# Moving the transposed row maxima of the attention loop to another PSUM bank, with the waits that guarded the old place

A Trainium2 kernel in raw Bass, reviewed for correctness before it was run.

## The reference

~~~python
import numpy as np
import jax
import jax.numpy as jnp
def _softmax(x, axis=-1):
    return jax.nn.softmax(x, axis=axis)
def _gelu(x):
    return jax.nn.gelu(x, approximate=True)
def _silu(x):
    return jax.nn.silu(x)
def _sigmoid(x):
    return jax.nn.sigmoid(x)
def _layernorm(x, axis=-1, eps=1e-05):
    m = jnp.mean(x, axis=axis, keepdims=True)
    v = jnp.var(x, axis=axis, keepdims=True)
    return (x - m) / jnp.sqrt(v + eps)
def _scatter_add(tgt, idx, src, axis=0):
    return tgt.at[idx].add(src)
def _segment_sum(src, seg, n):
    return jax.ops.segment_sum(src, seg, n)
kernel_name = 'mk_flamingo_gated_d1_seqx_r8_6bb5d5'
def setup_inputs(seed: int=0):
    np.random.seed(seed)
    _w = jnp.asarray
    def _rec_inputs():
        import jax
        import jax.numpy as jnp
        _rk = jax.random.key(seed)
        x = -1.394e-06 + 0.9999 * jax.random.normal(jax.random.fold_in(_rk, 1), (64, 128, 128), jnp.float32)
        _lenS = 128 - jax.random.randint(jax.random.fold_in(_rk, 7), (64,), 0, max(1, 128 // 4) + 1, jnp.int32)
        _lenS2 = 77 - jax.random.randint(jax.random.fold_in(_rk, 8), (64,), 0, max(1, 77 // 4) + 1, jnp.int32)
        _ctx_1024P = jax.random.normal(jax.random.fold_in(_rk, 11), (64, 16, 128), jnp.float32)
        _ctx_1024c = jax.random.dirichlet(jax.random.fold_in(_rk, 511), 0.3 * jnp.ones((16,), jnp.float32), (64, 77))
        _ctx_1024t = jnp.einsum('bsk,bkd->bsd', _ctx_1024c, _ctx_1024P)
        _ctx_1024t = _ctx_1024t * jax.lax.rsqrt(jnp.mean(jnp.square(_ctx_1024t)) + 1e-12) * 0.953939
        ctx_1024 = -0.000292821 + 1.00034 * (_ctx_1024t + 0.3 * jax.random.normal(jax.random.fold_in(_rk, 611), (64, 77, 128), jnp.float32))
        _validS = jnp.arange(128)[None, :] < _lenS[:, None]
        _validS2 = jnp.arange(77)[None, :] < _lenS2[:, None]
        _causal = jnp.tril(jnp.ones((128, 128), dtype=bool))
        mask_1x1xSxS2_ik0 = jnp.where(jnp.broadcast_to(_validS2[0:1, None, None, :], (1, 1, 128, 77)), 0, 1).astype(jnp.int32)
        _g = jax.random.normal(jax.random.fold_in(_rk, 9001), (2, 1), jnp.float32)
        _g = jnp.sign(_g) * jnp.maximum(jnp.abs(_g), 1.0) + (_g == 0) * 1.0
        g_xattn = _g[0]
        g_ffn = _g[1]
        return (x, ctx_1024, mask_1x1xSxS2_ik0, g_xattn, g_ffn)
    x, ctx_1024, mask_1x1xSxS2_ik0, g_xattn, g_ffn = _rec_inputs()
    def _L0_xattn_setup():
        import jax, jax.numpy as jnp
        import numpy as np
        from math import sqrt
        HEADS = 16
        D_MODEL = 128
        HEAD_DIM = D_MODEL // HEADS
        B, SEQ = (2, 256)
        key = jax.random.key(seed)
        ks = jax.random.split(key, 8)
        k = jax.random.normal(ks[0], (B, SEQ, D_MODEL), dtype=jnp.float32)
        q = jax.random.normal(ks[1], (B, SEQ, D_MODEL), dtype=jnp.float32)
        v = jax.random.normal(ks[2], (B, SEQ, D_MODEL), dtype=jnp.float32)
        mask = jnp.tril(jnp.ones((SEQ, SEQ), dtype=jnp.int32))[None, None, :, :]
        s = 1.0 / sqrt(HEAD_DIM)
        Wq = jax.random.normal(ks[3], (HEAD_DIM, HEAD_DIM), dtype=jnp.float32) * s
        Wk = jax.random.normal(ks[4], (HEAD_DIM, HEAD_DIM), dtype=jnp.float32) * s
        Wv = jax.random.normal(ks[5], (HEAD_DIM, HEAD_DIM), dtype=jnp.float32) * s
        Wo = jax.random.normal(ks[6], (D_MODEL, D_MODEL), dtype=jnp.float32) * (1.0 / sqrt(D_MODEL))
        bo = jax.random.normal(ks[7], (D_MODEL,), dtype=jnp.float32) * 0.01
        return {'key': k, 'query': q, 'value': v, 'mask': mask, 'Wq': Wq, 'Wk': Wk, 'Wv': Wv, 'Wo': Wo, 'bo': bo}
    _L0_xattn_all = _L0_xattn_setup()
    _L0_xattn_in = {k: v for k, v in _L0_xattn_all.items() if k in ('Wq', 'Wk', 'Wv', 'Wo', 'bo')}
    del _L0_xattn_all
    def _L0_ffn_setup():
        import jax, jax.numpy as jnp
        import numpy as np
        D_MODEL = 128
        EXPERT_DIM = 256
        N_EXPERTS = 8
        LN_EPS = 1e-05
        def _bit_quant(W):
            scale = jnp.clip(jnp.mean(jnp.abs(W), axis=-1, keepdims=True), 1e-05, None)
            w_q = jnp.clip(jnp.round(W / scale), -1.0, 1.0) * scale
            return W + jax.lax.stop_gradient(w_q - W)
        key = jax.random.key(seed)
        ks = jax.random.split(key, 7)
        x = jax.random.normal(ks[0], (4, 256, D_MODEL), dtype=jnp.float32)
        shared_w1 = jax.random.normal(ks[1], (EXPERT_DIM, D_MODEL), dtype=jnp.float32) / np.sqrt(EXPERT_DIM)
        shared_w2 = jax.random.normal(ks[2], (D_MODEL, EXPERT_DIM), dtype=jnp.float32) / np.sqrt(D_MODEL)
        expert_w1 = jax.random.normal(ks[3], (N_EXPERTS, EXPERT_DIM, D_MODEL), dtype=jnp.float32) / np.sqrt(EXPERT_DIM)
        expert_w2 = jax.random.normal(ks[4], (N_EXPERTS, D_MODEL, EXPERT_DIM), dtype=jnp.float32) / np.sqrt(D_MODEL)
        router_w = 0.02 * jax.random.normal(ks[5], (N_EXPERTS, D_MODEL), dtype=jnp.float32)
        ln_gamma = jnp.ones((D_MODEL,), dtype=jnp.float32)
        ln_beta = jnp.zeros((D_MODEL,), dtype=jnp.float32)
        return {'x': x, 'shared_w1': shared_w1, 'shared_w2': shared_w2, 'expert_w1': expert_w1, 'expert_w2': expert_w2, 'router_w': router_w, 'ln_gamma': ln_gamma, 'ln_beta': ln_beta}
    _L0_ffn_all = _L0_ffn_setup()
    _L0_ffn_in = {k: v for k, v in _L0_ffn_all.items() if k in ('shared_w1', 'shared_w2', 'expert_w1', 'expert_w2', 'router_w', 'ln_gamma', 'ln_beta')}
    del _L0_ffn_all
    return {'x': x, 'ctx_1024': ctx_1024, 'mask_1x1xSxS2_ik0': mask_1x1xSxS2_ik0, 'g_xattn': g_xattn, 'g_ffn': g_ffn, 'L0_xattn_Wq': _L0_xattn_in['Wq'], 'L0_xattn_Wk': _L0_xattn_in['Wk'], 'L0_xattn_Wv': _L0_xattn_in['Wv'], 'L0_xattn_Wo': _L0_xattn_in['Wo'], 'L0_xattn_bo': _L0_xattn_in['bo'], 'L0_ffn_shared_w1': _L0_ffn_in['shared_w1'], 'L0_ffn_shared_w2': _L0_ffn_in['shared_w2'], 'L0_ffn_expert_w1': _L0_ffn_in['expert_w1'], 'L0_ffn_expert_w2': _L0_ffn_in['expert_w2'], 'L0_ffn_router_w': _L0_ffn_in['router_w'], 'L0_ffn_ln_gamma': _L0_ffn_in['ln_gamma'], 'L0_ffn_ln_beta': _L0_ffn_in['ln_beta']}
def reference(x, ctx_1024, mask_1x1xSxS2_ik0, g_xattn, g_ffn, L0_xattn_Wq, L0_xattn_Wk, L0_xattn_Wv, L0_xattn_Wo, L0_xattn_bo, L0_ffn_shared_w1, L0_ffn_shared_w2, L0_ffn_expert_w1, L0_ffn_expert_w2, L0_ffn_router_w, L0_ffn_ln_gamma, L0_ffn_ln_beta):
    import jax
    import jax.numpy as jnp
    def _L0_xattn_ref(key, query, value, mask, Wq, Wk, Wv, Wo, bo):
        import jax, jax.numpy as jnp
        import numpy as np
        from math import sqrt
        HEADS = 16
        D_MODEL = 128
        HEAD_DIM = D_MODEL // HEADS
        B, SEQ = (2, 256)
        b, q_len, d = query.shape
        k_len = key.shape[1]
        hd = d // HEADS
        k = key.reshape(b, k_len, HEADS, hd)
        q = query.reshape(b, q_len, HEADS, hd)
        v = value.reshape(b, k_len, HEADS, hd)
        k = jnp.einsum('bkhd,ed->bkhe', k, Wk)
        q = jnp.einsum('bqhd,ed->bqhe', q, Wq)
        v = jnp.einsum('bvhd,ed->bvhe', v, Wv)
        product = jnp.einsum('bqhd,bkhd->bhqk', q, k)
        product = jnp.where(mask == 0, jnp.float32(-1e+20), product)
        product = product / jnp.float32(sqrt(hd))
        score = jax.nn.softmax(product, axis=-1)
        out = jnp.einsum('bhqv,bvhd->bqhd', score, v).reshape(b, q_len, d)
        out = out @ Wo.T + bo
        return out
    def _L0_ffn_ref(x, shared_w1, shared_w2, expert_w1, expert_w2, router_w, ln_gamma, ln_beta):
        import jax, jax.numpy as jnp
        import numpy as np
        D_MODEL = 128
        EXPERT_DIM = 256
        N_EXPERTS = 8
        LN_EPS = 1e-05
        def _bit_quant(W):
            scale = jnp.clip(jnp.mean(jnp.abs(W), axis=-1, keepdims=True), 1e-05, None)
            w_q = jnp.clip(jnp.round(W / scale), -1.0, 1.0) * scale
            return W + jax.lax.stop_gradient(w_q - W)
        mu = jnp.mean(x, axis=-1, keepdims=True)
        var = jnp.mean(jnp.square(x - mu), axis=-1, keepdims=True)
        h = (x - mu) / jnp.sqrt(var + LN_EPS) * ln_gamma + ln_beta
        sw1, sw2 = (_bit_quant(shared_w1), _bit_quant(shared_w2))
        shared_out = jax.nn.silu(jnp.einsum('btd,fd->btf', h, sw1)) @ sw2.T
        probs = jax.nn.softmax(h @ router_w.T, axis=-1)
        top_prob = jnp.max(probs, axis=-1)
        top_idx = jnp.argmax(probs, axis=-1)
        ew1, ew2 = (_bit_quant(expert_w1), _bit_quant(expert_w2))
        h1 = jax.nn.silu(jnp.einsum('btd,efd->ebtf', h, ew1))
        eo = jnp.einsum('ebtf,edf->ebtd', h1, ew2)
        gate = jax.nn.one_hot(top_idx, N_EXPERTS, dtype=h.dtype) * top_prob[..., None]
        routed_out = jnp.einsum('ebtd,bte->btd', eo, gate)
        return shared_out + routed_out
    x = x + jnp.tanh(g_xattn[0]) * _L0_xattn_ref(ctx_1024, _layernorm(x, axis=-1), ctx_1024, mask_1x1xSxS2_ik0, L0_xattn_Wq, L0_xattn_Wk, L0_xattn_Wv, L0_xattn_Wo, L0_xattn_bo)
    x = x + jnp.tanh(g_ffn[0]) * _L0_ffn_ref(_layernorm(x, axis=-1), L0_ffn_shared_w1, L0_ffn_shared_w2, L0_ffn_expert_w1, L0_ffn_expert_w2, L0_ffn_router_w, L0_ffn_ln_gamma, L0_ffn_ln_beta)
    return x
_drawn_inputs = setup_inputs
def setup_inputs(seed=0):
    import zlib
    import numpy as np
    out = dict(_drawn_inputs(seed))
    spreads = {'L0_ffn_ln_gamma': (1.0, 0.2), 'L0_ffn_ln_beta': (0.0, 0.362)}
    factors = {'L0_xattn_bo': 7.789}
    for name, (base, spread) in spreads.items():
        noise = np.random.default_rng([zlib.crc32(name.encode()), seed]).standard_normal(out[name].shape)
        drawn = base * np.exp(spread * noise) if base else spread * noise
        out[name] = jnp.asarray(drawn.astype(out[name].dtype))
    for name, factor in factors.items():
        out[name] = (out[name] * factor).astype(out[name].dtype)
    return out
~~~

## The kernel before

This version passed the check below.

Parts that the change does not touch are left out, as marked.

~~~python
import numpy as np
import concourse.bass as bass
from concourse import mybir
from contextlib import ExitStack
FP32 = mybir.dt.float32
BF16 = mybir.dt.bfloat16
I32 = mybir.dt.int32
FP32R = mybir.dt.float32r
ALU = mybir.AluOpType
ACT = mybir.ActivationFunctionType
AX = mybir.AxisListType
P = 128
B, SQ, D = 64, 128, 128
SK = 77
H = 16
HD = D // H
GH = 4
G = H // GH
GR = P // G
GK = GH * SK
SP = SK + 1
CH = 3
CR = GH * SP // CH
PIECES = 6
QB = 4
NQ = B // QB
XC = 8
QUANT = 14
E, F = 8, 256
FB = F // P
NE = E + 1
EPS = 1e-5
TOKENS = B * SQ
REGION = TOKENS + P
ROW = D + 4
NT = -(-(TOKENS // P + E - 1) // 12) * 12
LG = 384
RK = LG + 4 * 8
TOT = RK + 4 * 8
PARTS = 3
MR = P - SK
PAYS = 4
SLOTS = 6
NG = NT // 2 // SLOTS
MASKED = -1e20
BANK = 512
def ge(eng, sem, value):
    if not isinstance(value, int) or value > 0:
        eng.wait_ge(sem, value)
def build(nc, A):
    ctx = ExitStack()
    with ctx:
        def sb(name, shape, dt=FP32):
            return ctx.enter_context(nc.sbuf_tensor(name, shape, dt))
        def sem(name):
            return ctx.enter_context(nc.semaphore(name))
        PS = ctx.enter_context(nc.psum_tensor("PS", [P, 8, BANK], FP32))
        X = sb("X", [P, B, ROW])
        ctxq = sb("ctxq", [CR, 2, QB, CH, D])
        own = sb("own", [CR, CH, GR])
        ident = sb("ident", [P, P])
        identb = sb("identb", [P, P], BF16)
        ones = sb("ones", [P, P])
        headsel = sb("headsel", [P, H, HD])
        rowsel = sb("rowsel", [P, GH])
        pairsel = sb("pairsel", [P, G, GH, SP], BF16)
        mask_i = sb("mask_i", [P, SK], I32)
        maskneg = sb("maskneg", [P, GH, SK], BF16)
        maskpad = sb("maskpad", [P, P], BF16)
        seen = sb("seen", [P, 1])
        moving = sb("moving", [P, P], BF16)
        wq8 = sb("wq8", [P, HD])
        wk8 = sb("wk8", [P, HD])
        wv8 = sb("wv8", [P, HD])
        wq_bd = sb("wq_bd", [P, H, HD])
        wk_bd = sb("wk_bd", [P, H, HD])
        wv_bd = sb("wv_bd", [P, H, HD])
        wo_sb = sb("wo_sb", [P, D])
        woT = sb("woT", [P, D])
        MT = sb("MT", [P, P])
        WVO = sb("WVO", [P, D])
        gx = sb("gx", [P, 1])
        gf = sb("gf", [P, 1])
        tgx = sb("tgx", [P, 1])
        tgf = sb("tgf", [P, 1])
        bo = sb("bo", [P, D])
        gamma = sb("gamma", [P, 1])
        beta = sb("beta", [P, 1])
        w1n = sb("w1n", [P, NE, FB, D])
        w2n = sb("w2n", [P, NE, F])
        wabs = sb("wabs", [P, NE, FB])
        half = sb("half", [P, NE, FB])
        nhalf = sb("nhalf", [P, NE, FB])
        wabs2 = sb("wabs2", [P, NE])
        half2 = sb("half2", [P, NE])
        nhalf2 = sb("nhalf2", [P, NE])
        rw = sb("rw", [E, D])
        carrier = sb("carrier", [P, 1])
        RWT = sb("RWT", [P, E])
# ... lines 100 to 117 left out
        nm_rest = sb("nm_rest", [P, H])
        nm3 = sb("nm3", [P, PARTS * H], BF16)
        shared = sb("shared", [P, 2 * G * CH * P])
        PT = shared[0:CR, :].rearrange("p (s g c) -> p s g c", s=2, g=G)
# ... lines 122 to 190 left out
        split_step, nm_split = sem("split_step"), sem("nm_split")
        nmT_psum, moving_ready = sem("nmT_psum"), sem("moving_ready")
        shifted, exp_done = sem("shifted"), sem("exp_done")
        pv_done, o_ready, proj_done, x1_done = sem("pv_done"), sem("o_ready"), sem("proj_done"), sem("x1_done")
# ... lines 195 to 208 left out
        N_W = 8
        FIRST = B // XC
        @block.sync
        def _(sp):
# ... lines 213 to 216 left out
            def load_ctx(q, s):
                ge(sp, vm_ready, QB * (q - 1))
                for i in range(GH):
                    row, end = i * SP, i * SP + SK
# ... lines 221 to 227 left out
            def load_ctxp(q):
                ge(sp, ctxT_psum, q)
                sp.dma_start(ctxp[:], A["ctx"][q * QB:(q + 1) * QB].rearrange("b k d -> k b d")).then_inc(ctxp_in, 16)
            load_x(0)
# ... lines 232 to 257 left out
            def group(g, first=False):
                for k in range(SLOTS):
                    if not first:
                        sp.wait_ge(out_done[k], 32 * g)
                    for a in range(2):
                        row = sp.value_load(tile_row[0:1, bass.ds((g * SLOTS + k) * 2 + a, 1)], min_val=0, max_val=E * REGION)
                        sp.dma_start(tin[:, k, a, :], A["rows"][bass.ds(row, P), :]).then_inc(tile_in[k], 16)
            group(0, True)
            with sp.Fori(0, NG - 1) as gi:
                group(gi + 1)
# ... lines 268 to 270 left out
        def _(pool):
# ... lines 272 to 286 left out
            step(nc.gpsimd.memset(onesb[:], 1.0))
            step(nc.gpsimd.tensor_copy(identb[:], ident[:]))
            step(nc.gpsimd.memset(maskpad[:], 0.0))
            pool.sem_inc(masks_early, 1)
# ... lines 291 to 302 left out
            def expand_keys(b):
                q, j = b // QB, b % QB
                pool.wait_ge(kp_copied, q + 1)
                ge(pool, shifted, 2 * (b - 2 * QB) + 2)
                nc.gpsimd.tensor_tensor(kbd[:, q % 2, j, :, 0:SK], kp[:, j].unsqueeze(1).broadcast_to([P, GH, SK]),
                                        rowsel[:].unsqueeze(2).broadcast_to([P, GH, SK]), ALU.mult).then_inc(kbd_ready, 1)
# ... lines 309 to 312 left out
            step(nc.gpsimd.affine_select(out=pairs, in_=pairs, compare_op=ALU.not_equal, fill=1.0,
                                         base=-MR, pattern=[[0, H], [-1, SK]], channel_multiplier=1))
            for part_ in range(PARTS):
                step(nc.gpsimd.affine_select(out=pairs, in_=pairs, compare_op=ALU.not_equal, fill=1.0,
                                             base=-part_ * H, pattern=[[-1, H], [0, SK]], channel_multiplier=1))
# ... lines 318 to 334 left out
            def make_vm(b):
                q, j = b // QB, b % QB
                if j == 0:
                    pool.wait_ge(ctx_in[q % 2], 16 * PIECES * (q // 2 + 1))
                ge(pool, pv_done, b - 1)
                nc.gpsimd.tensor_tensor(two_heads(vm[:, b % 2], P, GR), two_heads(ctxq[:, q % 2, j], D, GR),
                                        two_heads(own[:], GR, 0), ALU.mult).then_inc(vm_ready, 1)
            def split_max(b):
                pool.wait_ge(max_ready, 2 * b + 2)
                ge(pool, nmT_psum, b)
                nc.gpsimd.tensor_copy(nm3[:, 0:H], nm[:, b % 2]).then_inc(split_step, 1)
                pool.wait_ge(split_step, 3 * b + 1)
                nc.gpsimd.tensor_tensor(nm_rest[:], nm[:, b % 2], nm3[:, 0:H], ALU.subtract).then_inc(split_step, 1)
                pool.wait_ge(split_step, 3 * b + 2)
                nc.gpsimd.tensor_copy(nm3[:, H:2 * H], nm_rest[:]).then_inc(split_step, 1)
                pool.wait_ge(split_step, 3 * b + 3)
                nc.gpsimd.tensor_tensor(nm3[:, 2 * H:3 * H], nm_rest[:], nm3[:, H:2 * H], ALU.subtract).then_inc(nm_split, 1)
            def root(q, part_):
                of = slice(q * QB, (q + 1) * QB)
# ... lines 354 to 406 left out
        def _(dve):
# ... lines 408 to 473 left out
            def take_max(b, u):
                dve.wait_ge(scores_ready, 2 * b + u + 1)
                ge(dve, nm_split, b - 1)
                nc.vector.tensor_reduce(nm[:, b % 2, 2 * u * GH:2 * (u + 1) * GH].rearrange("p (g i) -> p g i", g=2),
                                        PS[:, 0:2, 0:GK].rearrange("p g (i k) -> p g i k", k=SK),
                                        AX.X, ALU.max, negate=True).then_inc(max_ready, 1)
            def normalise(b):
                dve.wait_ge(pv_done, b + 1)
                nc.vector.reciprocal(rinv[:], PS[:, 7, P:2 * P]).then_inc(rinv_done, 1)
                dve.wait_ge(rinv_done, b + 1)
                ge(dve, proj_done, b)
                nc.vector.tensor_tensor(oT[:], PS[:, 7, 0:P], rinv[:], ALU.mult).then_inc(o_ready, 1)
            def residual(b):
# ... lines 487 to 523 left out
            def sum_sizes(e):
                step(nc.vector.tensor_reduce(wabs[:, e], w1n[:, e], AX.X, ALU.add, apply_absolute_value=True))
                step(nc.vector.tensor_reduce(wabs2[:, e:e + 1], w2n[:, e], AX.X, ALU.add, apply_absolute_value=True))
            def thresholds():
                step(nc.vector.tensor_scalar(wabs[:], wabs[:], 1.0 / D, 1e-5, ALU.mult, ALU.max))
# ... lines 529 to 635 left out
            def normalise_tile(g, k):
                n = g * SLOTS + k
                dve.wait_ge(tile_in[k], 32 * (g + 1))
                ge(dve, tileT_psum, n - 1)
                for a in range(2):
                    ins = nc.vector.tensor_scalar(xh[:, k % 2, a], tin[:, k, a, 0:D], tin[:, k, a, D:D + 1],
                                                  tin[:, k, a, D + 1:D + 2], ALU.mult, ALU.add)
                ins.then_inc(xh_ready, 1)
            def split(g, k):
                n = g * SLOTS + k
                s = k % 2
                dve.wait_ge(tileT_copied, n + 1)
                ge(dve, zr_psum, n - 1)
                for part_, (src, to) in enumerate(((hT[:, s], rest[:]), (rest[:], hpart[:, s, 2]))):
                    nc.vector.tensor_copy(hpart[:, s, part_], src).then_inc(h_part, 1)
# ... lines 651 to 669 left out
            def group(g, first=False, last=False):
                for k in range(SLOTS):
# ... lines 672 to 681 left out
                    elif not first:
                        combine(g - 1, SLOTS - 1)
            group(0, first=True)
            with dve.Fori(0, NG - 2) as gi:
                group(gi + 1)
            group(NG - 1, last=True)
            combine(NG - 1, SLOTS - 1)
        @block.scalar
        def _(act):
            for t, name, arrived in ((wq8, "Wq", qk_in), (wk8, "Wk", qk_in), (wv8, "Wv", w_in)):
                w = A[name]
                act.dma_start(t[:], bass.AP(w.tensor, w.offset, [[0, H], [HD, HD], [1, HD]])).then_inc(arrived, 16)
                if name == "Wk":
                    act.dma_start(mask_i[:], A["mask"][0, 0]).then_inc(qk_in, 16)
            act.dma_start(wo_sb[:], A["Wo"][:, :]).then_inc(w_in, 16)
            act.dma_start(gx[:], A["g_x"].unsqueeze(0).broadcast_to([P, 1])).then_inc(w_in, 16)
            act.dma_start(gf[:], A["g_f"].unsqueeze(0).broadcast_to([P, 1])).then_inc(w_in, 16)
            act.dma_start(bo[:], A["bo"].unsqueeze(0).broadcast_to([P, D])).then_inc(w_in, 16)
            act.dma_start(gamma[:], A["gamma"].unsqueeze(1)).then_inc(w_in, 16)
            act.dma_start(beta[:], A["beta"].unsqueeze(1)).then_inc(w_in, 16)
            act.dma_start(rw[:], A["rw"][:, :]).then_inc(w_in, 16)
            def roots_of(of, nth):
                act.wait_ge(var_ready, nth)
                nc.scalar.activation(sd[:, of], ve[:, of], ACT.Sqrt).then_inc(sd_ready, 1)
            roots_of(slice(0, FIRST), 1)
            def normalised(to, b):
                return nc.scalar.activation(to[:, b % QB, :], X[:, b, 0:D], ACT.Identity, bias=nmr[:, b:b + 1], scale=rstd[:, b:b + 1])
            def make_xn(q, pair):
                if q == 2:
                    act.wait_ge(stats_ready, 2)
                if pair == 0:
                    ge(act, xT_psum, q)
                normalised(xn, QB * q + 2 * pair)
                ins = normalised(xn, QB * q + 2 * pair + 1)
                if pair == 1:
                    ins.then_inc(xn_ready, 1)
            def make_h(q, pair):
                if pair == 0:
                    act.wait_ge(root_step, 10 * q + 10)
                    ge(act, hT_psum, q)
                for b in (QB * q + 2 * pair, QB * q + 2 * pair + 1):
                    ins = nc.scalar.activation(hx[:, b % QB, :], X[:, b, 0:D], ACT.Identity, bias=X[:, b, D + 1:D + 2], scale=X[:, b, D:D + 1])
                if pair == 1:
                    ins.then_inc(h_ready, 1)
            def copy_h(q):
                act.wait_ge(hT_psum, q + 1)
                nc.scalar.activation(hq[:], PS[:, 6, :], ACT.Identity,
                                     bias=beta[:], scale=gamma[:]).then_inc(hT_copied, 1)
            def copy_xT(q):
                act.wait_ge(xT_psum, q + 1)
                ge(act, shifted, 2 * QB * (q - 1))
                nc.scalar.copy(xT[:, q % 2], PS[:, 6, :]).then_inc(xT_copied, 1)
            def copy_ctxT(q):
                act.wait_ge(ctxT_psum, q + 1)
                nc.scalar.copy(ctxT[:], PS[:, 6, 0:QB * SK]).then_inc(ctxT_copied, 1)
            def copy_kp(q):
                act.wait_ge(kp_psum, q + 1)
                ge(act, kbd_ready, QB * q)
                nc.scalar.copy(kp[:].rearrange("p j k -> p (j k)"), PS[:, 6, 0:QB * SK]).then_inc(kp_copied, 1)
            def copy_max(b):
                act.wait_ge(nmT_psum, b + 1)
                ge(act, shifted, 2 * b)
                nc.scalar.copy(moving[0:PARTS * H, :], PS[0:PARTS * H, 6, 0:P]).then_inc(moving_ready, 1)
            def exps(b, u):
                act.wait_ge(shifted, 2 * b + 2 - u)
                ge(act, pv_done, b - 1)
                nc.scalar.activation(PT[:, b % 2, 2 * u:2 * u + 2, :], PS[0:CR, 2 + 2 * u:4 + 2 * u, 0:CH * P], ACT.Exp,
                                     scale=float(1.0 / np.sqrt(HD))).then_inc(exp_done, 1)
            copy_ctxT(0)
            copy_kp(0)
            act.wait_ge(stats_ready, 1)
            make_xn(0, 0)
            make_xn(0, 1)
            act.wait_ge(maskT_psum, 1)
            nc.scalar.copy(moving[:], PS[:, 5, 0:P]).then_inc(maskT_copied, 1)
            act.wait_ge(maskT_copied, 1)
            copy_xT(0)
            act.wait_ge(w_in, 16 * N_W)
            nc.scalar.activation(tgx[:], gx[:], ACT.Tanh)
            nc.scalar.activation(tgf[:], gf[:], ACT.Tanh).then_inc(tanh_ready, 1)
            copy_ctxT(1)
            make_xn(1, 0)
            def exp_logits(q):
                act.wait_ge(top_ready, q + 1)
                ge(act, pos_ready, q)
                nc.scalar.activation(gate[:], lg[:, q * QB:(q + 1) * QB], ACT.Exp).then_inc(gexp_ready, 1)
            def scale_w2(e):
                act.wait_ge(quantised, e + 1)
                nc.scalar.activation(w2n[:, e], w2n[:, e], ACT.Identity, scale=wabs2[:, e:e + 1]).then_inc(w2_scaled, 1)
            for t in range(B + 3):
                q, j = t // QB, t % QB
                if 2 <= t < B + 2:
                    exps(t - 2, 0)
                if 1 <= t < B + 1:
                    copy_max(t - 1)
                if j == 0 and q + 1 < NQ:
                    copy_kp(q + 1)
                if j == 1 and q + 1 < NQ:
                    copy_xT(q + 1)
                if j == 2 and q + 2 < NQ:
                    copy_ctxT(q + 2)
                if j == 3 and 2 <= q < NQ:
                    copy_h(q - 2)
                if 1 <= t < B + 1:
                    exps(t - 1, 1)
                if t == 3:
                    roots_of(slice(FIRST, B), 2)
                if t == 4:
                    make_xn(2, 0)
                if j == 0 and q + 1 < NQ:
                    make_xn(q + 1, 1)
                if t > 3 and j == 3 and q + 2 < NQ:
                    make_xn(q + 2, 0)
                if j in (1, 2) and q >= 2:
                    make_h(q - 2, j - 1)
                if j == 1 and q >= 3:
                    exp_logits(q - 3)
                if QUANT + 2 * NE + 1 < t <= QUANT + 3 * NE + 1:
                    scale_w2(t - QUANT - 2 * NE - 2)
            copy_h(NQ - 2)
            exp_logits(NQ - 2)
            make_h(NQ - 1, 0)
            make_h(NQ - 1, 1)
            copy_h(NQ - 1)
            exp_logits(NQ - 1)
            def copy_tileT(g, k):
                n = g * SLOTS + k
                act.wait_ge(tileT_psum, n + 1)
                ge(act, split_done, n - 1)
                nc.scalar.activation(hT[:, k % 2], PS[:, 6, 0:2 * P], ACT.Identity,
                                     bias=beta[:], scale=gamma[:]).then_inc(tileT_copied, 1)
            def silus(g, k, experts):
                n = g * SLOTS + k
                s = k % 2
                act.wait_ge(zs_psum, n + 1)
                ge(act, y_psum, n - 1)
                for f in range(FB):
                    if f == 1:
# ... lines 820 to 825 left out
                ins.then_inc(silu_done, 1)
            act.wait_ge(tables_ready, 1)
            act.wait_ge(wT_copied, NE)
            copy_tileT(0, 0)
            def group(g, last=False):
                experts = nc.values_load_multi_w_load_instructions(
                    tile_e[0:1, bass.ds(2 * SLOTS * g, 2 * SLOTS)], engines=[mybir.EngineType.Activation], min_val=0, max_val=E - 1,
                    skip_runtime_bounds_check_because="tile_e is a count of 0 or more, kept to E - 1 by a minimum")[1]
                for k in range(SLOTS):
                    if k < SLOTS - 1:
                        copy_tileT(g, k + 1)
                    elif not last:
                        copy_tileT(g + 1, 0)
                    silus(g, k, experts[2 * k:2 * k + 2])
            group(0)
            with act.Fori(0, NG - 2) as gi:
                group(gi + 1)
            group(NG - 1, last=True)
        @block.tensor
        def _(pe):
            def keep_busy(n):
                for _ in range(n):
                    nc.tensor.matmul(PS[:, 3, :], onesb[:], onesb[:].unsqueeze(1).broadcast_to([P, BANK // P, P]),
                                     start=True, stop=True)
            pe.wait_ge(masks_early, 1)
            keep_busy(6)
            pe.wait_ge(qk_ready, 1)
            nc.tensor.matmul(PS[:, 1, 0:P], wk_bd[:].rearrange("p h d -> p (h d)"),
                             wq_bd[:].rearrange("p h d -> p (h d)"), start=True, stop=True).then_inc(MT_psum, 1)
            def transpose_x(q):
                pe.wait_ge(xn_ready, q + 1)
                for j in range(QB):
                    ins = nc.tensor.transpose(PS[:, 6, j * P:(j + 1) * P], xn[:, j, :], ident[:])
                ins.then_inc(xT_psum, 1)
            def transpose_ctx(q):
                pe.wait_ge(ctxp_in, 16 * (q + 1))
                for j in range(QB):
                    ins = nc.tensor.transpose(PS[:, 6, j * SK:(j + 1) * SK], ctxp[:, j, :], ident[0:SK, 0:SK])
                ins.then_inc(ctxT_psum, 1)
            def project_keys(q):
                pe.wait_ge(ctxT_copied, q + 1)
                nc.tensor.matmul(PS[:, 6, 0:QB * SK], MT[:], ctxT[:], start=True, stop=True).then_inc(kp_psum, 1)
            def put_mask(b, u):
                ge(pe, max_ready, 2 * b + u)
                for v in range(2):
                    nc.tensor.matmul(PS[:, v, 0:GK], identb[:], maskneg[:].rearrange("p i k -> p (i k)"),
                                     start=True, stop=False)
            def scores(b, u):
                q, j = b // QB, b % QB
                if u == 0:
                    if j == 0:
                        pe.wait_ge(xT_copied, q + 1)
                    pe.wait_ge(kbd_ready, b + 1)
                for v in range(2):
                    g = 2 * u + v
                    r = slice(g * GR, (g + 1) * GR)
                    ins = nc.tensor.matmul(PS[:, v, 0:GK].rearrange("p (i k) -> p i k", k=SK), xT[r, q % 2, j * P:(j + 1) * P],
                                           kbd[r, q % 2, j, :, 0:SK], start=False, stop=True, tile_position=(g * GR, 0))
                ins.then_inc(scores_ready, 1)
            def transpose_max(b):
                pe.wait_ge(nm_split, b + 1)
                misc_free(b)
                nc.tensor.matmul(PS[0:PARTS * H, 6, 0:P], nm3[:], identb[:], start=True, stop=True).then_inc(nmT_psum, 1)
            def scores_of_pairs(b, u):
                q, j = b // QB, b % QB
                ge(pe, exp_done, 2 * b - u)
                for c in range(CH):
                    for g in (2 * u, 2 * u + 1):
                        r = slice(g * GR, (g + 1) * GR)
                        nc.tensor.matmul(PS[0:CR, 2 + g, c * P:(c + 1) * P],
                                         kbd[r, q % 2, j].rearrange("p i k -> p (i k)")[:, c * CR:(c + 1) * CR],
                                         xT[r, q % 2, j * P:(j + 1) * P], start=c == 0, stop=False,
                                         tile_position=(g * GR, 0), skip_group_check=True)
            def shift(b, u):
                pe.wait_ge(moving_ready, b + 1)
                if b == 0:
                    pe.wait_ge(pairs_ready, 1)
                    pe.wait_ge(maskT_copied, 1)
                for g in (2 * u, 2 * u + 1):
                    for c in range(CH):
                        ins = nc.tensor.matmul(PS[0:CR, 2 + g, c * P:(c + 1) * P],
                                               pairsel[:, g].rearrange("p i k -> p (i k)")[:, c * CR:(c + 1) * CR],
                                               moving[:], start=False, stop=c == CH - 1, skip_group_check=True)
                ins.then_inc(shifted, 1)
            def weigh(b):
                pe.wait_ge(exp_done, 2 * b + 2)
                ge(pe, o_ready, b)
                ge(pe, x1_done, b)
                for w, col in ((own[:], P), (vm[:, b % 2], 0)):
                    if col == 0:
                        pe.wait_ge(vm_ready, b + 1)
                    for c in range(CH):
                        for g in range(G):
                            ins = nc.tensor.matmul(PS[g * GR:(g + 1) * GR, 7, col:col + P], w[:, c, :] if col else w[:, c, g, :],
                                                   PT[:, b % 2, g, c * P:(c + 1) * P], start=c == 0, stop=c == CH - 1,
                                                   tile_position=(0, g * GR))
                ins.then_inc(pv_done, 1)
            def rank_rows(q, bank):
                pe.wait_ge(eq_ready, q + 1)
                of = [eqb[:, q * QB + i] for i in range(QB)]
                for i in range(QB - 1):
                    n = QB - 1 - i
                    nc.tensor.matmul(PS[:, bank, RK + (i + 1) * E:TOT].rearrange("p (b e) -> p b e", e=E), onesb[:],
                                     of[i].unsqueeze(1).broadcast_to([P, n, E]), start=i == 0, stop=False,
                                     skip_group_check=True)
                nc.tensor.matmul(PS[:, bank, RK:TOT], trib[:], eqb[:, q * QB:(q + 1) * QB].rearrange("p b e -> p (b e)"),
                                 start=False, stop=True, skip_group_check=True)
                for i in range(QB):
                    ins = nc.tensor.matmul(PS[:, bank, TOT:TOT + E], onesb[:], of[i], start=i == 0, stop=i == QB - 1,
                                           skip_group_check=True)
                return ins
            def project(b, logits_of=None, ranks_of=None):
                pe.wait_ge(o_ready, b + 1)
                ge(pe, x1_done, b)
                if b == 0:
                    pe.wait_ge(bo_ready, 1)
                nc.tensor.matmul(PS[:, 7, 2 * P:2 * P + D], oT[:], WVO[:], start=True, stop=False)
                ins = nc.tensor.matmul(PS[:, 7, 2 * P:2 * P + D], onesb[:], bo3[:], start=False, stop=True)
                if logits_of is not None:
                    ins = logits()
                if ranks_of is not None:
                    rank_rows(ranks_of, 7).then_inc(ranks_psum, 1)
                ins.then_inc(proj_done, 1)
            def transpose_h(q):
                pe.wait_ge(h_ready, q + 1)
                for j in range(QB):
                    ins = nc.tensor.transpose(PS[:, 6, j * P:(j + 1) * P], hx[:, j, :], ident[:])
                ins.then_inc(hT_psum, 1)
            def logits(bank=7):
                for j in range(QB):
                    ins = nc.tensor.matmul(PS[:, bank, LG + j * E:LG + (j + 1) * E],
                                           hq[:, j * P:(j + 1) * P], RWT[:], start=True, stop=True)
                return ins
            def misc_free(b):
                q, j = b // QB, b % QB
                if j == 0 and q + 1 < NQ:
                    pe.wait_ge(kp_copied, q + 2)
                if j == 1 and q + 1 < NQ:
                    pe.wait_ge(xT_copied, q + 2)
                if j == 2 and q + 2 < NQ:
                    pe.wait_ge(ctxT_copied, q + 3)
                if j == 3 and q >= 2:
                    pe.wait_ge(hT_copied, q - 1)
            def misc(b):
                q, j = b // QB, b % QB
                ge(pe, moving_ready, b)
                if j == 0 and q + 1 < NQ:
                    project_keys(q + 1)
                if j == 1 and q + 1 < NQ:
                    transpose_x(q + 1)
                if j == 2 and q + 2 < NQ:
                    transpose_ctx(q + 2)
                if j == 3 and q >= 2:
                    transpose_h(q - 2)
            pe.wait_ge(maskpad_ready, 1)
            nc.tensor.matmul(PS[:, 5, 0:P], maskpad[:], identb[:], start=True, stop=True).then_inc(maskT_psum, 1)
            transpose_ctx(0)
            pe.wait_ge(MT_copied, 1)
            project_keys(0)
            keep_busy(6)
            pe.wait_ge(kp_copied, 1)
            transpose_x(0)
            keep_busy(4)
            pe.wait_ge(bd_ready, 1)
            nc.tensor.transpose(PS[:, 0, 0:P], wo_sb[:], ident[:]).then_inc(wo_psum, 1)
            pe.wait_ge(wo_copied, 1)
            nc.tensor.matmul(PS[:, 0, 0:P], wv_bd[:].rearrange("p h d -> p (h d)"), woT[:],
                             start=True, stop=True).then_inc(wvo_psum, 1)
            nc.tensor.transpose(PS[:, 4, 0:E], rw[:], ident[0:E, 0:E]).then_inc(rw_psum, 1)
            pe.wait_ge(rw_copied, 1)
            pe.wait_ge(xT_copied, 1)
            transpose_ctx(1)
            keep_busy(2)
            pe.wait_ge(ctxT_copied, 2)
            for t in range(B + 3):
                if t < B:
                    put_mask(t, 0)
                    scores(t, 0)
                if 1 <= t < B + 1:
                    scores_of_pairs(t - 1, 1)
                    transpose_max(t - 1)
                if t >= 3:
                    q, j = t // QB - 3, t % QB
                    project(t - 3, q if q >= 0 and j == 0 else None, q if q >= 0 and j == 2 else None)
                if t < B:
                    misc(t)
                    put_mask(t, 1)
                if 1 <= t < B + 1:
                    shift(t - 1, 1)
                if t < B:
                    scores(t, 1)
                if 1 <= t < B + 1:
                    scores_of_pairs(t - 1, 0)
                if 2 <= t < B + 2:
                    weigh(t - 2)
                if 1 <= t < B + 1:
                    shift(t - 1, 0)
            def transpose_weights(e):
                if e == 0:
                    pe.wait_ge(exp_done, 2 * B)
                    pe.wait_ge(w2_scaled, NE)
                if e >= 2:
                    pe.wait_ge(wT_copied, e - 1)
                for f in range(FB):
                    nc.tensor.transpose(PS[:, 2 + 2 * (e % 2), f * P:(f + 1) * P], w1n[:, e, f, :], ident[:])
                for f in range(FB):
                    ins = nc.tensor.transpose(PS[:, 3 + 2 * (e % 2), f * P:(f + 1) * P],
                                              w2n[:, e, f * P:(f + 1) * P], ident[:])
                ins.then_inc(wT_psum, 1)
            pe.wait_ge(moving_ready, B)
            transpose_h(NQ - 2)
            for e in (0, 1, 2):
                transpose_weights(e)
            pe.wait_ge(hT_copied, NQ - 1)
            pe.wait_ge(x1_done, B)
            pe.wait_ge(top_ready, NQ - 2)
            logits(7).then_inc(logits_done, 1)
            for e in (3, 4):
                transpose_weights(e)
            rank_rows(NQ - 2, 0).then_inc(ranks_psum, 1)
            for e in (5, 6):
                transpose_weights(e)
            transpose_h(NQ - 1)
            pe.wait_ge(hT_copied, NQ)
            logits(1).then_inc(logits_done, 1)
            for e in (7, 8):
                transpose_weights(e)
            rank_rows(NQ - 1, 7).then_inc(ranks_psum, 1)
            def load_experts(first_tile, n):
                return nc.values_load_multi_w_load_instructions(
                    tile_e[0:1, bass.ds(first_tile, n)], engines=[mybir.EngineType.PE], min_val=0, max_val=E - 1,
                    skip_runtime_bounds_check_because="tile_e is a count of 0 or more, kept to E - 1 by a minimum")[1]
            def transpose_tile(g, k):
                n = g * SLOTS + k
                pe.wait_ge(xh_ready, n + 1)
                ge(pe, tileT_copied, n)
                for a in range(2):
                    ins = nc.tensor.transpose(PS[:, 6, a * P:(a + 1) * P], xh[:, k % 2, a], ident[:])
                ins.then_inc(tileT_psum, 1)
            def first_layer(g, k, experts):
                n = g * SLOTS + k
                s = k % 2
                pe.wait_ge(split_done, n + 1)
                ge(pe, silu_done, n - 1)
                for f in range(FB):
                    for h in range(3):
                        ins = nc.tensor.matmul(PS[:, s, f * 2 * P:(f + 1) * 2 * P], W1T[:, E, f, :], hpart[:, s, h],
                                               start=h == 0, stop=h == 2)
                ins.then_inc(zs_psum, 1)
                for a in range(2):
                    e = experts[a]
                    for f in range(FB):
                        for h in range(3):
                            ins = nc.tensor.matmul(PS[:, 2 + s, (2 * a + f) * P:(2 * a + f + 1) * P],
                                                   W1T[:, bass.ds(e, 1), f, :].squeeze(1), hpart[:, s, h, a * P:(a + 1) * P],
                                                   start=h == 0, stop=h == 2)
                ins.then_inc(zr_psum, 1)
            def second_layer(g, k, experts):
                n = g * SLOTS + k
                s = k % 2
                pe.wait_ge(silu_done, n + 1)
                ge(pe, res_ready, n - 1)
                for a in range(2):
                    for f in range(FB):
                        nc.tensor.matmul(PS[:, 4 + s, 2 * a * P:(2 * a + 1) * P], h1s[:, s, f, a * P:(a + 1) * P],
                                         W2T[:, E, f, :], start=f == 0, stop=f == FB - 1)
                    e = experts[a]
                    for f in range(FB):
                        ins = nc.tensor.matmul(PS[:, 4 + s, (2 * a + 1) * P:(2 * a + 2) * P], h1r[:, s, a, f],
                                               W2T[:, bass.ds(e, 1), f, :].squeeze(1), start=f == 0, stop=f == FB - 1)
                ins.then_inc(y_psum, 1)
# ... lines 1097 to 1099 left out
            def group(g, first=False, last=False):
# ... lines 1101 to 1113 left out
                return experts[2 * SLOTS - 2:]
            group(0, first=True)
            with pe.Fori(0, NG - 2) as gi:
                group(gi + 1)
            second_layer(NG - 1, SLOTS - 1, group(NG - 1, last=True))
NAMES = {"x": "x", "ctx": "ctx_1024", "mask": "mask_1x1xSxS2_ik0", "g_x": "g_xattn", "g_f": "g_ffn",
         "Wq": "L0_xattn_Wq", "Wk": "L0_xattn_Wk", "Wv": "L0_xattn_Wv", "Wo": "L0_xattn_Wo", "bo": "L0_xattn_bo",
         "sw1": "L0_ffn_shared_w1", "sw2": "L0_ffn_shared_w2", "ew1": "L0_ffn_expert_w1",
         "ew2": "L0_ffn_expert_w2", "rw": "L0_ffn_router_w", "gamma": "L0_ffn_ln_gamma", "beta": "L0_ffn_ln_beta"}
def kernel(**inputs):
# ... lines 1124 to 1127 left out
    for short, name in NAMES.items():
        a = np.ascontiguousarray(inputs[name])
        arrays[f"in_{short}"] = a
        args[short] = nc.dram_tensor(f"in_{short}", a.shape, mybir.dt.from_np(a.dtype), kind="ExternalInput").ap()
    args["out"] = nc.dram_tensor("out", (B, SQ, D), FP32, kind="ExternalOutput").ap()
    args["rows"] = nc.dram_tensor("rows", (E * REGION + P, ROW), FP32, kind="Internal").ap()
# ... lines 1134 to 1137 left out
~~~

## The change

The transposed, three-part row maxima leave PSUM bank 6, which they shared with the key projections and the x, context and h transposes. They go to the free columns 384 to 511 of bank 0, behind the 308 columns of scores. `transpose_max` then no longer waits for the bank 6 copies, and `misc` no longer waits for `copy_max`. Bank 6 is guarded only by the copy of its previous user, through `misc_free(b - 1)`, so the tensor engine should stall less in each trip.

~~~diff
--- before.py
+++ after.py
@@ -34,8 +34,9 @@
 REGION = TOKENS + P
 ROW = D + 4
 NT = -(-(TOKENS // P + E - 1) // 12) * 12
 LG = 384
+NM = 384
 RK = LG + 4 * 8
 TOT = RK + 4 * 8
 PARTS = 3
 MR = P - SK
@@ -740,9 +741,9 @@
                 nc.scalar.copy(kp[:].rearrange("p j k -> p (j k)"), PS[:, 6, 0:QB * SK]).then_inc(kp_copied, 1)
             def copy_max(b):
                 act.wait_ge(nmT_psum, b + 1)
                 ge(act, shifted, 2 * b)
-                nc.scalar.copy(moving[0:PARTS * H, :], PS[0:PARTS * H, 6, 0:P]).then_inc(moving_ready, 1)
+                nc.scalar.copy(moving[0:PARTS * H, :], PS[0:PARTS * H, 0, NM:NM + P]).then_inc(moving_ready, 1)
             def exps(b, u):
                 act.wait_ge(shifted, 2 * b + 2 - u)
                 ge(act, pv_done, b - 1)
                 nc.scalar.activation(PT[:, b % 2, 2 * u:2 * u + 2, :], PS[0:CR, 2 + 2 * u:4 + 2 * u, 0:CH * P], ACT.Exp,
@@ -883,10 +884,9 @@
                                            kbd[r, q % 2, j, :, 0:SK], start=False, stop=True, tile_position=(g * GR, 0))
                 ins.then_inc(scores_ready, 1)
             def transpose_max(b):
                 pe.wait_ge(nm_split, b + 1)
-                misc_free(b)
-                nc.tensor.matmul(PS[0:PARTS * H, 6, 0:P], nm3[:], identb[:], start=True, stop=True).then_inc(nmT_psum, 1)
+                nc.tensor.matmul(PS[0:PARTS * H, 0, NM:NM + P], nm3[:], identb[:], start=True, stop=True).then_inc(nmT_psum, 1)
             def scores_of_pairs(b, u):
                 q, j = b // QB, b % QB
                 ge(pe, exp_done, 2 * b - u)
                 for c in range(CH):
@@ -967,9 +967,10 @@
                 if j == 3 and q >= 2:
                     pe.wait_ge(hT_copied, q - 1)
             def misc(b):
                 q, j = b // QB, b % QB
-                ge(pe, moving_ready, b)
+                if b > 0:
+                    misc_free(b - 1)
                 if j == 0 and q + 1 < NQ:
                     project_keys(q + 1)
                 if j == 1 and q + 1 < NQ:
                     transpose_x(q + 1)
@@ -1031,9 +1032,9 @@
                 for f in range(FB):
                     ins = nc.tensor.transpose(PS[:, 3 + 2 * (e % 2), f * P:(f + 1) * P],
                                               w2n[:, e, f * P:(f + 1) * P], ident[:])
                 ins.then_inc(wT_psum, 1)
-            pe.wait_ge(moving_ready, B)
+            misc_free(B - 1)
             transpose_h(NQ - 2)
             for e in (0, 1, 2):
                 transpose_weights(e)
             pe.wait_ge(hT_copied, NQ - 1)
~~~

## The check

The check is the build for the chip, then a run in the instruction-level simulator with its race detector on. The run must end, and the outputs must be finite and agree with the reference within bounds. The ways it can end:

A. it passes
B. a data race: two accesses to the same memory (SBUF, PSUM or DRAM) that nothing orders, a PSUM bank conflict among them
C. a semaphore race: a wait that different increments can meet, or an increment or clear that is not ordered with a wait and can change what the wait sees
D. deadlock or hang: instructions wait on each other for ever, whether the build finds the cycle, the simulator stops, or the run times out
E. NaN or inf turns up in an output or on the way
F. wrong values: finite, but they differ from the reference by more than the check allows
G. a read of memory that was never written or still holds another tile's data, or an access out of bounds
H. the build refuses the kernel: no space, an operand or instruction that the hardware rules do not allow, or a check of the builder such as low-precision accumulation
I. the chip stops the program with an error

## The review, before the run

**Bank 0, columns.** `put_mask` and `scores` write `PS[:, v, 0:GK]`, and GK = 4·77 = 308. The new slot is `NM:NM + P` = 384:512, which ends exactly at the bank's 512 words. No bytes overlap. Bank ownership is a separate question.

**Bank 0, PE write against DVE read (least trusted).** In trip t, PE issues `put_mask(t, 0)`, `scores(t, 0)`, `scores_of_pairs(t-1, 1)` and then `transpose_max(t-1)`.
- `scores(t, 0)` raises `scores_ready` to 2t+1. That releases `take_max(t, 0)`, which reads `PS[:, 0:2, 0:GK]` on all 128 partitions.
- `transpose_max(t-1)` waits only for `nm_split` ≥ t. The pool gives that after `max_ready` ≥ 2t, which is `take_max(t-1, 1)`.
- PE first waits for `max_ready` ≥ 2t+1 in `put_mask(t, 1)`, after the transpose.
- In the other direction, `take_max(t, 0)` waits for `nm_split` ≥ t-1 and never for `nmT_psum`.

At t = 1, the DVE read needs `scores_ready` ≥ 3 and the PE write needs `nm_split` ≥ 1, from `max_ready` ≥ 2. Neither implies the other. The write covers partitions 0 to 47 of bank 0, quadrants 0 and 1, which the DVE read also covers. The Trainium skill's page "PSUM — Partial Sum Buffer" says that two engines on one bank and quadrant collide even at disjoint columns, and that the hardware does not arbitrate.

**Bank 0, ACT read against PE write.** `copy_max(t-1)` reads bank 0 after `nmT_psum` ≥ t. PE goes on to `project`, `misc(t)` and `put_mask(t, 1)`, which writes bank 0. The old `ge(pe, moving_ready, b)` in `misc` stood before that write. It is gone, and `moving_ready` is now first awaited in `shift(t-1, 1)`, after `put_mask(t, 1)`. This pair is unordered too. So are `copy_max(t-1)` and `take_max(t, 0)`, two engines reading one bank.

The rest of the kernel keeps to whole banks. `weigh` waits for `x1_done` although the residual's project columns, 2P:3P, are disjoint from its own 0:2P. A detector that knows banks would therefore accept the old version and object here.

**Accumulation bits.** The new `start=True` clears bits in bank 0, but `scores(t, 0)` has already closed its group with `stop=True` on the same in-order engine. The next `put_mask` opens with `start=True`. The maxima come from a single matmul, and a clear leaves data alone. Safe.

**Reuse of the new slot.** `transpose_max(t)` comes after `shift(t-1, 1)`, which waits for `moving_ready` ≥ t. So `copy_max(t-1)` has finished. Safe.

**Bank 6.** Each `misc(b)` now waits for the copy of trip b-1's item:
- j=1 waits `kp_copied` ≥ q+2 and j=2 waits `xT_copied` ≥ q+2.
- j=3 waits `ctxT_copied` ≥ q+3. At q = NQ-2 there is no such item, and the x copy was already awaited at j=2.
- j=0 waits for the previous h copy; when there was none, `project_keys` itself waits for `ctxT_copied`.
- Trip 0 follows `pe.wait_ge(ctxT_copied, 2)`.
- In the tail, `misc_free(B - 1)` waits `hT_copied` ≥ NQ-2, the count after h(NQ-3). Safe.

**Deadlock.** `misc_free(t-1)` used to stand earlier in the same trip, in `transpose_max(t-1)`. Moving it later and dropping a wait adds no cycle. Increment counts are unchanged.

**Reads and shapes.** The matmul writes 48 partitions by 128 columns, and ACT reads exactly those. Bank 0's tail user, `rank_rows(NQ-2, 0)`, comes after `shift` has waited for `moving_ready` ≥ B. Numerics are unchanged.

Chances: A 0.10, B 0.84, C 0.01, D 0.01, E 0.005, F 0.01, G 0.01, H 0.01, I 0.005.

Forecast: B.

## The result

The version failed with a data race.

~~~text
PsumBankConflict: PSUM bank conflict (core 0): DVE READ(PS) and the earlier PE WRITE(PS) both use PSUM bank 0, partitions 0-31, and nothing orders them: the earlier instruction is PE instruction #56 and engine DVE is only synchronized with PE instructions through #49. Two engines may not access one 2048-byte PSUM bank within the same 32-partition quadrant at the same time, reads included and whether or not their bytes overlap (here partitions 0-47 on PE and 0-127 on DVE): the bank is one single-ported RAM per partition and the hardware does not arbitrate. On trn2 the NEFF runs to completion and NRT reports TRAINIUM_NC_ERROR_TYPE_PSUM_COLLISION (NRT_EXEC_COMPLETED_WITH_ERR, code 1004), a colliding read can return corrupted data and a colliding Activation or DVE write is mostly dropped; measured for every pairing of a PE write, an Activation read or write and a DVE read or write in one block, clean across quadrants and across banks. Order the two with a semaphore wait, or put them on different banks. (neuron-cc's scheduler fences such pairs, in a pass concourse does not run; Tile serializes the accesses to each PSUM bank.)
Prior Instruction I-6679 :  PE Matmult wait:S[nm_split]>=1 out=[dt.float32@PS_set+384:[[4096, 48], [1, 128]]] in=[dt.bfloat16@identb_set:[[128, 128], [1, 128]], dt.bfloat16@nm3_set:[[48, 128], [1, 48]]] start_tensor_calc=True stop_tensor_calc=True tile_size=(128, 64) tile_position=(0, 0)  update:S[nmT_psum]++1
Current Instruction I-2605 : DVE TensorReduce wait:S[scores_ready]>=3 out=[dt.float32@nm_set+16:[[32, 128], [1, 8]]] in=[dt.float32@PS_set:[[4096, 128], [512, 2], [77, 4], [1, 77]]] op=AluOpType.max axis=AxisListType.X negate=True  update:S[max_ready]++1
~~~

## The repair

A later version passed the same check. Against the failing version:

~~~diff
--- before.py
+++ after.py
@@ -29,19 +29,18 @@
 E, F = 8, 256
 FB = F // P
 NE = E + 1
 EPS = 1e-5
 TOKENS = B * SQ
 REGION = TOKENS + P
 ROW = D + 4
 NT = -(-(TOKENS // P + E - 1) // 12) * 12
 LG = 384
-NM = 384
 RK = LG + 4 * 8
 TOT = RK + 4 * 8
 PARTS = 3
 MR = P - SK
 PAYS = 4
 SLOTS = 6
 NG = NT // 2 // SLOTS
 MASKED = -1e20
 BANK = 512
@@ -736,19 +735,19 @@
                 act.wait_ge(ctxT_psum, q + 1)
                 nc.scalar.copy(ctxT[:], PS[:, 6, 0:QB * SK]).then_inc(ctxT_copied, 1)
             def copy_kp(q):
                 act.wait_ge(kp_psum, q + 1)
                 ge(act, kbd_ready, QB * q)
                 nc.scalar.copy(kp[:].rearrange("p j k -> p (j k)"), PS[:, 6, 0:QB * SK]).then_inc(kp_copied, 1)
             def copy_max(b):
                 act.wait_ge(nmT_psum, b + 1)
                 ge(act, shifted, 2 * b)
-                nc.scalar.copy(moving[0:PARTS * H, :], PS[0:PARTS * H, 0, NM:NM + P]).then_inc(moving_ready, 1)
+                nc.scalar.copy(moving[0:PARTS * H, :], PS[0:PARTS * H, 2, 0:P]).then_inc(moving_ready, 1)
             def exps(b, u):
                 act.wait_ge(shifted, 2 * b + 2 - u)
                 ge(act, pv_done, b - 1)
                 nc.scalar.activation(PT[:, b % 2, 2 * u:2 * u + 2, :], PS[0:CR, 2 + 2 * u:4 + 2 * u, 0:CH * P], ACT.Exp,
                                      scale=float(1.0 / np.sqrt(HD))).then_inc(exp_done, 1)
             copy_ctxT(0)
             copy_kp(0)
             act.wait_ge(stats_ready, 1)
             make_xn(0, 0)
@@ -879,19 +878,20 @@
                     pe.wait_ge(kbd_ready, b + 1)
                 for v in range(2):
                     g = 2 * u + v
                     r = slice(g * GR, (g + 1) * GR)
                     ins = nc.tensor.matmul(PS[:, v, 0:GK].rearrange("p (i k) -> p i k", k=SK), xT[r, q % 2, j * P:(j + 1) * P],
                                            kbd[r, q % 2, j, :, 0:SK], start=False, stop=True, tile_position=(g * GR, 0))
                 ins.then_inc(scores_ready, 1)
             def transpose_max(b):
                 pe.wait_ge(nm_split, b + 1)
-                nc.tensor.matmul(PS[0:PARTS * H, 0, NM:NM + P], nm3[:], identb[:], start=True, stop=True).then_inc(nmT_psum, 1)
+                ge(pe, exp_done, 2 * b)
+                nc.tensor.matmul(PS[0:PARTS * H, 2, 0:P], nm3[:], identb[:], start=True, stop=True).then_inc(nmT_psum, 1)
             def scores_of_pairs(b, u):
                 q, j = b // QB, b % QB
                 ge(pe, exp_done, 2 * b - u)
                 for c in range(CH):
                     for g in (2 * u, 2 * u + 1):
                         r = slice(g * GR, (g + 1) * GR)
                         nc.tensor.matmul(PS[0:CR, 2 + g, c * P:(c + 1) * P],
                                          kbd[r, q % 2, j].rearrange("p i k -> p (i k)")[:, c * CR:(c + 1) * CR],
                                          xT[r, q % 2, j * P:(j + 1) * P], start=c == 0, stop=False,
~~~

## Which parts matter

Each of these was run through the same check:

- only the part of the repair at lines 745 to 745 (from `nc.scalar.copy(moving[0:PARTS * H, :], PS[0:PARTS * H, 0, NM:NM + P]).`) of the failing version: read memory that it had not written, or went out of bounds ("RuntimeError: Attempt to read data for psum tensor PS (id: 1) accessed memory that's uninitialized")
- only the part of the repair at lines 888 to 888 (from `nc.tensor.matmul(PS[0:PARTS * H, 0, NM:NM + P], nm3[:], identb[:], sta`) of the failing version: read memory that it had not written, or went out of bounds ("RuntimeError: Attempt to read data for psum tensor PS (id: 1) accessed memory that's uninitialized")
- the repair without its part at lines 38 to 38 (from `NM = 384`) of the failing version: passed the check

## Why

**The fault.** `transpose_max` now writes `PS[0:PARTS * H, 0, NM:NM + P]`, partitions 0 to 47 of bank 0. `take_max` reads `PS[:, 0:2, 0:GK]`, all partitions of banks 0 and 1. The bytes are disjoint (384:512 against 0:308), but the bank and the quadrants are shared, and no semaphore orders the two.

**The message, counted out.** `wait:S[nm_split]>=1` is `pe.wait_ge(nm_split, b + 1)` with b = 0, so the PE write is `transpose_max(0)`, issued in trip t = 1. `wait:S[scores_ready]>=3` is `2 * b + u + 1` with b = 1 and u = 0. The output offset `nm_set+16` is `nm[:, 1, ...]`, so the reader is `take_max(1, 0)`.

In trip 1 PE runs `scores(1, 0)`, whose last matmul raises `scores_ready` to 3. `scores_of_pairs(0, 1)` follows with 3 · 2 = 6 matmuls, and then `transpose_max(0)`. The transpose is therefore the seventh PE matmul after the one that released DVE. That fits the report: DVE synchronized "through #49", the write at #56.

Neither side waits for the other:
- `transpose_max(0)` needs `nm_split` ≥ 1, which follows from `max_ready` ≥ 2, that is from `take_max(0, 1)`.
- `take_max(1, 0)` has `ge(dve, nm_split, b - 1)`, which is zero here and emits no wait.

**The repair.** The maxima move to `PS[0:PARTS * H, 2, 0:P]`, which `take_max` never touches. Bank 2 has an idle window at that point:
- Its last reader is `exps(b - 1, 0)`. ACT issues one `exps` at t = 1 and two in each trip from t = 2 to t = B, so this one brings `exp_done` to 2b. The added `ge(pe, exp_done, 2 * b)` waits for exactly that.
- Its next writer is `scores_of_pairs(b, 0)`, later in the same PE trip. Before it stands `shift(b, 1)` with `pe.wait_ge(moving_ready, b + 1)`, so `copy_max(b)` has finished reading.
- That writer opens with `start=c == 0`, so the maxima left in the bank are overwritten.

This cures the fault: in the attention loop bank 0 goes back to the masked scores alone, under the old `scores_ready` and `max_ready` waits.

**Which lines matter.** The `copy_max` line and the `transpose_max` hunk must change together. Either one alone leaves reader and writer in different banks, and both runs ended with "accessed memory that's uninitialized". Deleting `NM = 384` is tidying: the repair without it passed. The changes to `misc` and to the tail, which replace `moving_ready` by `misc_free`, remain in the passing version and are not the cause.

**Not settled.** The added `exp_done` wait was never run apart from its matmul. By reading, it is needed: `scores_of_pairs(b, 1)` waits only for 2b - 1, so the transpose could otherwise overwrite scores that `exps(b - 1, 0)` is still reading (not run). The failing version has two further unordered bank 0 pairs by reading: `copy_max` against `put_mask(t, 1)`, and `copy_max` against `take_max`. The printed report names only the PE and DVE pair, so no run shows them reported. The move to bank 2 removes both.

## On a chip

It could do harm on a chip: the Trainium skill's "PSUM — Partial Sum Buffer" says that a PE write and a VectorE read on one bank and quadrant at the same time raise `PSUM_COLLISION` even at disjoint columns, and that the colliding read mostly returns wrong data. Here that read produces the row maxima; whether the two overlap in time in this kernel is not shown.

## The review in hindsight

The review was right, and named the pair and the trip that the tool reported. What decided it was separating the two questions, "No bytes overlap. Bank ownership is a separate question.", and then looking for an order in both directions: "`take_max(t, 0)` waits for `nm_split` ≥ t-1 and never for `nmT_psum`". Putting t = 1 into the waits gave `scores_ready` ≥ 3 against `nm_split` ≥ 1, the same two values the message prints.

One supporting step was thinner. "The rest of the kernel keeps to whole banks" is backed by one instance, the `ge(pe, x1_done, b)` in `weigh`. The forecast did not need it: the check's own list counts a PSUM bank conflict as a data race, and the skill page on PSUM says that disjoint columns still collide.

## What to carry to other kernels

When a result moves into the free columns of a PSUM bank, list every engine that touches that bank and quadrant, and find a wait for each pair in both directions; disjoint columns do not count as an order. Look instead for a bank whose last reader and next writer already leave a window at that point in the loop, wait for that last reader, and check that the next writer waits for the moved slot's own reader. Move the writer and the reader of the slot together, since moving one alone here read unwritten PSUM.
